# A change to a kernel

A Trainium2 kernel in raw Bass for eight cores. Each change is traced through the code before it is run; then its result is given, and at the end why.

## The kernel

This version passes the check below. Parts that the changes do not touch are left out, as marked.

~~~python
from contextlib import ExitStack
import numpy as np
import concourse.bass as bass
from concourse import mybir
F32 = mybir.dt.float32
F16 = mybir.dt.float16
BF16 = mybir.dt.bfloat16
U32 = mybir.dt.uint32
ALU = mybir.AluOpType
ACT = mybir.ActivationFunctionType
X_AXIS = mybir.AxisListType.X
CORES = 8
P = 128
N, D = 256, 128
T = N // P
# ... lines 16 to 24 left out
W_SCALE = 64.0
# ... lines 26 to 30 left out
RING = 4
class Steps:
    def __init__(self, sem):
        self.sem, self.n = sem, 0
    def inc(self, ins):
        ins.then_inc(self.sem, 1)
        self.n += 1
    def link(self, eng, ins):
        ins.then_inc(self.sem, 1)
        self.n += 1
# ... lines 41 to 47 stand in the diff
        st.inc(ins)
    dve.wait_ge(st.sem, st.n)
    for t in range(T):
# ... lines 51 to 56 stand in the diff
        nc.vector.tensor_scalar(k.xn[:, t, :], k.x[:, t, :], k.mv[:, t, 0:1], k.std[:, t:t + 1],
                                ALU.subtract, ALU.mult).then_inc(k.ln_xn, 1)
    for p in prep:
        p.vector(dve)
def ln_std(nc, k, act, i):
    act.wait_ge(k.ln_var, i + 1)
    nc.scalar.activation(k.std[:, :], k.mv[:, :, 1], ACT.Sqrt, bias=k.ln_eps[:, 0:1]).then_inc(k.ln_std, 1)
def warm_up(nc, k, products, bank=5):
    for _ in range(products):
        nc.tensor.matmul(k.ps[:, bank, :], k.shift_zeros[:, 0:P], k.shift_zeros[:, :], start=True, stop=True)
def ln_tensor(nc, k, pe, i, prep=(), after=None):
# ... lines 68 to 73 left out
    for t in range(T):
        pe.wait_ge(k.ln_xn, T * i + t + 1)
        nc.tensor.transpose(k.ps[:, 7, t * P:(t + 1) * P], k.xn[:, t, :], k.ident).then_inc(k.ln_tp, 1)
    if WARM_TURNED[i]:
        warm_up(nc, k, WARM_TURNED[i])
def ln_scalar(nc, k, act, i, prep=()):
# ... lines 80 to 83 left out
    act.wait_ge(k.ln_tp, T * (i + 1))
    nc.scalar.activation(k.xnT[:, :], k.ps[:, 7, 0:N], ACT.Copy).then_inc(k.ln_T, 1)
# ... lines 86 to 92 stand in the diff
        self.pieces = []
        for tag in ("l0f", "l1f", "l2f", "l3f"):
            cols = k.d[tag + "_up"].shape[1]
            for a in range(0, cols, PIECE):
                self.pieces.append((tag, a, min(PIECE, cols - a), k.up_at[tag] + a))
        self.first = {tag: [p[0] for p in self.pieces].index(tag) for tag in ("l0f", "l1f", "l2f", "l3f")}
    def whole(self, nc, sp, name, dst, src):
        sp.dma_start(dst[:, :], src).then_inc(self.s[name], 16)
    def piece(self, nc, sp, p):
        tag, a, n, _ = self.pieces[p]
# ... lines 103 to 116 stand in the diff
        _, _, n, at = self.pieces[p]
        pool.wait_ge(self.s_hi, p + 1)
        for part in range(parts):
            a, b = n * part // parts, n * (part + 1) // parts
# ... lines 121 to 134 stand in the diff
        for name, dst in (("l0f_aux", k.aux["l0f"]), ("l0f_dn", k.dn["l0f"]), ("l2x", k.w["l2x"])):
            self.whole(nc, sp, name, dst, d[name])
# ... lines 137 to 141 left out
        for name, dst in (("gating", k.gating), ("l2m", k.w["l2m"]), ("l3x", k.w["l3x"]), ("l1f_dn", k.dn["l1f"])):
# ... lines 143 to 151 left out
        sp.wait_ge(attentions[2].done, 1)
        attentions[3].place_keys(nc, sp)
def mlstm(nc, k, prep):
    NH, HD = 4, 32
    W3 = N + P
    SCALE = float(1.0 / np.sqrt(HD))
# ... lines 158 to 163 stand in the diff
    cT = [k.P32[:, i, 512:512 + W3] for i in range(2)]
# ... lines 165 to 178 stand in the diff
    out = k.ps[:, 4, 0:T * NH * (HD + 1)].rearrange("p (t h e) -> p t h e", t=T, h=NH)
    def tensor(pe):
        pe.wait_ge(k.s_fill, 1)
        warm_up(nc, k, WARM_UP)
        pe.wait_ge(L.s["early"], 16)
        pe.wait_ge(L.s["ctx"], 16)
        for t in range(T):
            ins = nc.tensor.transpose(k.ps[:, 5, t * P:(t + 1) * P], k.ctx[:, t, :], k.ident)
        ins.then_inc(s_ctp, 1)
        ln_tensor(nc, k, pe, 0)
        pe.wait_ge(s_wkv, 1)
        pe.wait_ge(s_ctx, 1)
        gates = k.ps[0:36, 6, 0:N]
        nc.tensor.matmul(gates, wg[:, 1, :], k.ctxT[:, :], start=True, stop=False)
        pe.wait_ge(k.ln_T, 1)
        nc.tensor.matmul(gates, wg[:, 0, :], k.xnT[:, :], start=False, stop=True).then_inc(s_g, 1)
        def scores(r):
# ... lines 196 to 198 left out
            nc.tensor.matmul(st[:, N:W3], k.ctxT[hs, P:N], k.xnT[hs, P:N], start=True, stop=True).then_inc(s_st, 1)
        def mask(r):
# ... lines 201 to 209 stand in the diff
            nc.tensor.matmul(out[:, 0, r, :], c[:, 0:P], Vm[:, 0, r, :], start=True, stop=True)
            nc.tensor.matmul(out[:, 1, r, :], c[:, P:N], Vm[:, 0, r, :], start=True, stop=False)
            nc.tensor.matmul(out[:, 1, r, :], c[:, N:W3], Vm[:, 1, r, :], start=False, stop=True).then_inc(s_o, 1)
        def turn(i, src):
# ... lines 214 to 216 left out
            ins.then_inc(s_tp, 1)
# ... lines 218 to 220 left out
        pe.wait_ge(s_mask, 1)
        for r in (0, 1, 3):
            mask(r)
        pe.wait_ge(s_a, 1)
        mask(2)
        turn(0, a_)
        pe.wait_ge(L.s["first_rows"], 16)
        pe.wait_ge(s_ntop, 1)
        log_decay(0)
# ... lines 230 to 244 stand in the diff
        act.wait_ge(s_ctp, 1)
        nc.scalar.activation(k.ctxT[:, :], k.ps[:, 5, 0:N], ACT.Copy).then_inc(s_ctx, 1)
        ln_scalar(nc, k, act, 0)
        nc.scalar.preload_act_table_set("natural_log_exp_and_others")
# ... lines 249 to 256 stand in the diff
        for r in range(NH):
            act.wait_ge(s_lg, r + 1)
            if r >= 2:
                act.wait_ge(s_c, r - 1)
# ... lines 261 to 279 stand in the diff
        ln_vector(nc, k, dve, 0)
        dve.wait_ge(L.s["early"], 16)
        nc.vector.tensor_tensor(wg[:, 1], wg[:, 1], wg[:, 2], ALU.add).then_inc(s_wkv, 1)
        nc.vector.memset(zero, 0.0)
        nc.vector.tensor_copy(k.identb[:, :], k.ident)
        dve.wait_ge(L.s["consts"], 16)
        dve.wait_ge(L.s["first"], 16)
        nc.vector.tensor_copy(k.cmask[:, :], k.mask).then_inc(s_mask, 1)
        nc.vector.tensor_scalar(rms, k.rms_w, 1.0, float(np.sqrt(HD)), ALU.add, ALU.mult)
        dve.wait_ge(s_g, 1)
        st.link(dve, nc.vector.tensor_scalar(f_min, k.ps[f_row, 6, 0:N], k.gate_b[f_row, 1:2], None, ALU.add))
        nc.vector.scalar_tensor_tensor(e1, f_min, -1.0, f_min, ALU.mult, ALU.min).then_inc(s_abs, 1)
        st.link(dve, nc.vector.tensor_scalar(f_min, f_min, 0.0, None, ALU.min))
        dve.wait_ge(s_soft, 1)
        st.link(dve, nc.vector.tensor_tensor(lf, f_min, soft, ALU.subtract))
        st.link(dve, nc.vector.tensor_tensor_scan(cs, lf, zero, 0.0, ALU.add, ALU.add))
        nc.vector.scalar_tensor_tensor(a_, k.ps[i_row, 6, 0:N], k.gate_b[i_row, 0:1], cs, ALU.add, ALU.subtract).then_inc(s_a, 1)
# ... lines 297 to 302 stand in the diff
        nc.vector.tensor_copy(k.small[:, 0:half], cols_psum[:, 0:half]).then_inc(s_cols, 1)
        dve.wait_ge(s_tp, 2)
        nc.vector.tensor_copy(k.small[:, half:2 * half], cols_psum[:, half:2 * half])
        for r in range(NH):
            dve.wait_ge(s_st, r + 1)
            dve.wait_ge(s_d, r + 1)
            if r >= 2:
# ... lines 310 to 326 stand in the diff
        st.link(dve, nc.vector.scalar_tensor_tensor(k.x[:, :, :], k.attn[:, :, :], k.tanh_g[:, 0:1], k.x[:, :, :], ALU.mult, ALU.add))
    return dict(tensor=tensor, scalar=scalar, gpsimd=pool, vector=vector)
class Feed:
    def __init__(self, nc, k, tag, ln, E, K, kind, router, bias=None, guard=None):
        self.nc, self.k, self.tag, self.ln, self.E, self.K, self.kind = nc, k, tag, ln, E, K, kind
        self.router, self.bias, self.guard = router, bias, guard
        self.s_xh, self.s_xl, self.s_logits, self.s_arg, self.s_exp, self.s_G = k.feed_sems
        self.at = ("l0f", "l1f", "l2f", "l3f").index(tag) + 1
        E, K = self.E, self.K
        cut = lambda at, n: k.misc[:, at:at + T * n].rearrange("p (t e) -> p t e", t=T)
        self.pick, self.left = cut(0, E + 8), cut(96, E + 8)
        self.raw, self.ex, self.mask, self.pm = [cut(192 + 64 * i, E) for i in range(4)]
        self.top, self.one = cut(448, 8), k.misc[:, 464:464 + T]
        self.logits = k.ps[:, 7, N:N + T * E].rearrange("p (t e) -> p t e", t=T)
    def inputs_scalar(self, act, prep=()):
        nc, k = self.nc, self.k
# ... lines 343 to 352 stand in the diff
    def logits_tensor(self, pe, ready, count):
        nc, k = self.nc, self.k
        pe.wait_ge(ready, count)
        for t in range(T):
            ins = nc.tensor.matmul(self.logits[:, t, :], k.xnT[:, t * P:(t + 1) * P], self.router, start=True, stop=True)
# ... lines 358 to 364 stand in the diff
    def pads_vector(self, dve):
        self.nc.vector.memset(self.pick[:, :, self.E:], BIG)
    def pick_vector(self, dve):
        nc, st, E, K = self.nc, self.k.dve_steps, self.E, self.K
        logits = self.pick[:, :, 0:E]
        dve.wait_ge(self.s_logits, self.at)
        if self.kind == "sigmoid":
            nc.vector.tensor_copy(self.raw, self.logits).then_inc(self.s_arg, 1)
        if self.bias is None:
            st.link(dve, nc.vector.tensor_copy(logits, self.logits))
        else:
            st.link(dve, nc.vector.tensor_tensor(logits, self.logits, self.bias.unsqueeze(1).to_broadcast([P, T, E]), ALU.add))
# ... lines 377 to 383 stand in the diff
            ins = nc.vector.match_replace(self.left[:, t, 0:E + 8 - K], self.top[:, t, :], self.pick[:, t, 0:E + 8 - K], -BIG)
        st.link(dve, ins)
        st.link(dve, nc.vector.tensor_tensor(self.mask, logits, self.left[:, :, 0:E], ALU.not_equal))
    def weigh_vector(self, dve, midway=None, scale=1.0):
        nc, k, st, E = self.nc, self.k, self.k.dve_steps, self.E
# ... lines 389 to 394 stand in the diff
        if self.kind == "softmax_all":
            nc.vector.tensor_tensor(pm, ex, self.mask, ALU.mult)
# ... lines 397 to 407 left out
        nc.vector.scalar_tensor_tensor(k.G[:, :, 0:E], pm, scale, by_token, ALU.mult, ALU.mult).then_inc(self.s_G, 1)
        dve.wait_ge(self.s_G, self.at)
    def up(self, pe, out, col):
        nc, k = self.nc, self.k
        at = k.up_at[self.tag] + col
# ... lines 413 to 419 stand in the diff
    f = Feed(nc, k, tag, ln, E, 2, "softmax_top", router)
    H = [k.P32[:, i, :].rearrange("p (f n) -> p f n", f=NF) for i in range(R)]
# ... lines 422 to 428 left out
    s_up, s_act, s_xb, s_R, s_var, s_rs, s_gtp, s_gT, s_beta = [k.sem(f"{tag}_{n}") for n in (
        "up", "hidden", "residual", "summed", "var", "rstd", "gates_tp", "gates_T", "beta")]
    s_dn, k.l0f_var = k.l0f_downs, s_var
    bank = lambda e, b: k.ps[:, b, 0:N]
    down = lambda e: k.ps[:, 4 + e % R, 0:N].rearrange("p (t d) -> p t d", t=T)
    def tensor(pe):
# ... lines 435 to 450 left out
        for e in range(E + 1):
# ... lines 452 to 457 left out
            if e == 2:
                pe.wait_ge(f.s_G, f.at)
# ... lines 460 to 462 left out
            if e == 3:
                pe.wait_ge(s_gT, 1)
                for t in range(T):
                    ins = nc.tensor.matmul(k.ps[:, 7, t * P:(t + 1) * P], gT[:, t * P:(t + 1) * P], beta[0:E, :], start=True, stop=True)
                ins.then_inc(s_beta, 1)
# ... lines 468 to 474 stand in the diff
                act.wait_ge(s_dn, e - R + 1)
            for b in range(NF):
                i = e * NF + b
                act.wait_ge(s_up, i + 1)
                nc.scalar.activation(H[e % R][:, b, :], k.ps[:, b, 0:N], ACT.Gelu, bias=b1[:, i:i + 1],
                                     scale=1.0 / W_SCALE).then_inc(s_act, 1)
                if i % 2:
                    L.make_hi(nc, act, 4 + i // 8, i // 2 % 4, 4)
            if e == 2:
                act.wait_ge(s_gtp, 1)
                nc.scalar.activation(gT, k.ps[0:E, 6, 0:N], ACT.Copy).then_inc(s_gT, 1)
        nc.scalar.preload_act_table_set("sqrt_and_others")
    def pool(pool):
        pool.wait_ge(L.s["l0f_aux"], 16)
        pool.wait_ge(k.ln_xn, T * (ln + 1))
        def residual(e):
            if e >= 2:
                pool.wait_ge(s_R, e - 1)
            nc.gpsimd.tensor_tensor(xb[e % 2], k.xn[:, :, :], b2[:, e * D:(e + 1) * D].unsqueeze(1).to_broadcast([P, T, D]),
                                    ALU.add).then_inc(s_xb, 1)
        residual(0)
        residual(1)
        for e in range(E):
            pool.wait_ge(s_var, e + 1)
# ... lines 499 to 513 stand in the diff
            nc.vector.tensor_tensor(Rs[e % 2], down(e), xb[e % 2], ALU.add).then_inc(s_R, 1)
            dve.wait_ge(s_R, e + 1)
# ... lines 516 to 521 left out
            nc.vector.tensor_scalar(frs[e % 2], fmv[e % 2][:, :, 1], 1e-6, None, ALU.add).then_inc(s_var, 1)
# ... lines 523 to 545 left out
    return dict(tensor=tensor, scalar=scalar, gpsimd=pool, vector=vector)
class Gated:
    LAGS = {"swiglu": (5, 4, 4), "gelu": (3, 2, 1), "relu2": (4, 4, 4)}
    def __init__(self, nc, k, tag, kind, gi, units, shared, feed, b1=None, b2=None, make=(), ln=None, src=None, done=None):
        self.done = done
        self.nc, self.k, self.tag, self.kind, self.gi, self.f = nc, k, tag, kind, gi, feed
        self.units, self.shared, self.b1, self.b2, self.make, self.ln, self.src = units, shared, b1, b2, make, ln, src
        self.ring = 2 if kind == "swiglu" else 4
# ... lines 554 to 558 left out
        self.at = ("l1f", "l2f", "l3f").index(tag) + 1
        flat = k.P32[:, :, :].rearrange("p a b -> p (a b)")
# ... lines 561 to 569 left out
        return sum(1 for v in range(u) if v not in self.shared)
# ... lines 571 to 580 left out
    def tensor(self, pe):
        nc, k, f, L, U = self.nc, self.k, self.f, self.k.loads, len(self.units)
# ... lines 583 to 633 left out
        k.loads.need(pe, self.tag, (max(b for _, bs in banks for b in bs) + 1) * P - 1)
# ... lines 635 to 639 left out
        for bank, blocks in banks:
# ... lines 641 to 652 left out
    def scalar(self, act):
# ... lines 654 to 656 left out
        for s in self.steps():
            if s < U:
                bank, n = self.banks(s)[0][0], self.cols(s)
# ... lines 660 to 683 left out
        for _, p in self.make:
# ... lines 685 to 712 left out
    def split_gates(self, dve):
        nc, k, st, E = self.nc, self.k, self.k.dve_steps, self.f.E
        G, hi, lo = k.G[:, :, 0:E], k.G2[:, :, 0:E], k.G2[:, :, 32:32 + E]
        st.link(dve, nc.vector.tensor_copy(hi, G))
        nc.vector.tensor_tensor(lo, G, hi, ALU.subtract).then_inc(self.s_parts, 1)
    def vector(self, dve):
        nc, k, f, st, U = self.nc, self.k, self.f, self.k.dve_steps, len(self.units)
        f.pick_vector(dve)
        early = 0
        if self.kind != "gelu":
# ... lines 723 to 726 left out
            early = 3
# ... lines 728 to 748 left out
def gated_stage(nc, k, ln, g, prep=()):
    def tensor(pe):
        ln_tensor(nc, k, pe, ln, prep)
        g.tensor(pe)
    def scalar(act):
        g.f.inputs_scalar(act, prep)
        g.scalar(act)
    def pool(pool):
        g.pool(pool)
    def vector(dve):
        ln_vector(nc, k, dve, ln, prep)
        g.f.pads_vector(dve)
        g.f.inputs_vector(dve)
        g.vector(dve)
    return dict(tensor=tensor, scalar=scalar, gpsimd=pool, vector=vector)
def values_psum(k, a, bank, t):
    return k.ps[:, bank, t * P:t * P + NHEAD * a.dv].rearrange("p (h e) -> p h e", e=a.dv)
def values_copy(nc, k, a, bank):
    for t in range(T):
# ... lines 768 to 775 stand in the diff
        nc, k, a = self.nc, self.k, self.a
        pe.wait_ge(k.loads.s[a.in_sem], 16)
        if self.groups:
            for g, out in self.groups:
                ins = nc.tensor.matmul(out, a.w["k"][:, g * P:(g + 1) * P], k.ctxT[:, :], start=True, stop=True)
        else:
            for t in range(T):
                out = k.ps[:, self.bank, t * P:(t + 1) * P]
                ins = nc.tensor.matmul(out, k.ctxT[:, t * P:(t + 1) * P], a.w["v"], start=True, stop=a.bias_v is None)
                if a.bias_v is not None:
                    ins = nc.tensor.matmul(out, k.ones[0:1, :], a.bias_v[0:1, :], start=False, stop=True)
# ... lines 787 to 793 stand in the diff
            if self.part:
                act.wait_ge(self.s_packed, 1)
# ... lines 796 to 803 left out
        ins.then_inc(self.s_hi, 1)
    def vector(self, dve):
# ... lines 806 to 812 stand in the diff
            hi = k.hi[:, 4 + g % 2, :]
            if a.bias is None:
                ins = nc.vector.scalar_tensor_tensor(a.K[:, g, :], hi, a.sign_k, kk, ALU.mult, ALU.add)
            else:
                ins = nc.vector.scalar_tensor_tensor(a.K[:, g, :], kk, a.bias[:, 4 + g:5 + g], hi, ALU.add, ALU.add)
        ins.then_inc(self.s_packed, 1)
class ContextChoice:
    def __init__(self, nc, k, a, biased, banks):
        self.nc, self.k, self.a, self.biased, self.banks = nc, k, a, biased, banks
        self.s_p, self.s_hi = k.sem("choice_projected"), k.sem("choice_hi")
        self.kv = k.ps[:, banks[1], 0:T * 16].rearrange("p (t e) -> p t e", t=T)
    def tensor(self, pe):
        nc, k, a = self.nc, self.k, self.a
        pe.wait_ge(k.loads.s[a.in_sem], 16)
        for t in range(T):
            nc.tensor.matmul(self.kv[:, t, :], k.ctxT[:, t * P:(t + 1) * P], a.w["kv"], start=True, stop=True)
        nc.tensor.matmul(k.ps[:, self.banks[0], 0:N], a.w["full"], k.ctxT[:, :], start=True, stop=True).then_inc(self.s_p, 1)
# ... lines 830 to 833 left out
    def scalar(self, act):
        nc, k = self.nc, self.k
        act.wait_ge(k.s_fill, 3)
        act.wait_ge(self.s_p, 1)
        for part in (0, 2):
            nc.scalar.activation(self.spread(part), self.keys(), ACT.Copy)
        nc.scalar.activation(k.Vc[:, :, 0, :], self.kv[:, :, 8:16], ACT.Copy).then_inc(self.s_hi, 1)
        nc.scalar.activation(k.choice[:, :], k.ps[:, self.banks[0], 0:N], ACT.Copy).then_inc(self.s_hi, 1)
    def vector(self, dve):
        nc, k = self.nc, self.k
        dve.wait_ge(self.s_hi, 1)
        nc.vector.tensor_tensor(self.spread(1), self.keys(), self.spread(0), ALU.subtract)
        nc.vector.tensor_tensor(k.Vc[:, :, 1, :], self.kv[:, :, 8:16], k.Vc[:, :, 0, :], ALU.subtract)
        for a in self.biased:
            dve.wait_ge(k.loads.s[a.in_sem], 16)
            nc.vector.tensor_scalar(a.signed[:, 0:4], a.bias[:, 0:4], a.sign_q, None, ALU.mult)
            nc.vector.tensor_scalar(a.signed[:, 4:8], a.bias[:, 4:8], a.sign_k, k.shift_rows, ALU.mult, ALU.add).then_inc(a.s_sb, 1)
class Attention:
# ... lines 852 to 854 left out
    def __init__(self, nc, k, n, tag, ln, kd, dv, scale, w, K, V, in_sem, keys, bias=None, bias_v=None, done=None):
        self.done, self.after = done, None
        self.nc, self.k, self.n, self.tag, self.ln, self.kd, self.dv, self.scale = nc, k, n, tag, ln, kd, dv, scale
# ... lines 858 to 882 left out
        self.attn = k.attn[:, :, 0:NHEAD * dv].rearrange("p t (h e) -> p t h e", h=NHEAD)
# ... lines 884 to 907 left out
        ins = nc.tensor.matmul(self.q_psum(g), self.w["q"][:, g * P:(g + 1) * P], k.xnT[:, :], start=True, stop=True)
# ... lines 909 to 962 left out
        at = 2 * (g % 2)
# ... lines 964 to 1096 left out
        nc, k, st = self.nc, self.k, self.k.dve_steps
# ... lines 1098 to 1113 left out
        nc, k, st, dv = self.nc, self.k, self.k.dve_steps, self.dv
# ... lines 1115 to 1139 left out
        ins = nc.vector.tensor_tensor(self.attn, self.O[:, :, :, 0:dv], self.rs.unsqueeze(3).to_broadcast([P, T, NHEAD, dv]), ALU.mult)
# ... lines 1141 to 1185 left out
    def choice_vector(self, dve):
        nc, k, st = self.nc, self.k, self.k.dve_steps
        top = k.small[:, 64:80].rearrange("p (t j) -> p t j", t=T)
# ... lines 1189 to 1202 left out
def attention_stage(nc, k, a, add, prep=(), pieces=(), after=None):
    def tensor(pe):
        ln_tensor(nc, k, pe, a.ln, prep, after)
        a.tensor(pe)
    def scalar(act):
        ln_scalar(nc, k, act, a.ln, prep)
        a.scalar(act)
# ... lines 1210 to 1214 left out
    def vector(dve):
        ln_vector(nc, k, dve, a.ln, prep)
        a.vector(dve)
        k.dve_steps.link(dve, nc.vector.scalar_tensor_tensor(k.x[:, :, :], k.attn[:, :, :], k.tanh_g[:, add:add + 1], k.x[:, :, :],
                                                             ALU.mult, ALU.add))
    return dict(tensor=tensor, scalar=scalar, gpsimd=pool, vector=vector)
def projected_attention_stage(nc, k, a, add, w_out, later, prep=()):
    s_at = a.done
    s_tp, s_T, s_o = [k.sem(f"{a.tag}_{n}") for n in ("attn_tp", "attn_T", "projected")]
    def tensor(pe):
        ln_tensor(nc, k, pe, a.ln, prep)
        a.tensor(pe)
        warm_up(nc, k, WARM_OUT[0])
        pe.wait_ge(s_at, 1)
        for t in range(T):
            ins = nc.tensor.transpose(k.ps[:, 0, t * P:(t + 1) * P], k.attn[:, t, :], k.ident)
        ins.then_inc(s_tp, 1)
        warm_up(nc, k, WARM_OUT[1])
        pe.wait_ge(s_T, 1)
        for t in range(T):
            ins = nc.tensor.matmul(k.ps[:, 1, t * P:(t + 1) * P], k.attnT[:, t * P:(t + 1) * P], w_out, start=True, stop=True)
        ins.then_inc(s_o, 1)
    def scalar(act):
        ln_scalar(nc, k, act, a.ln, prep)
        a.scalar(act)
        act.wait_ge(s_tp, 1)
        nc.scalar.activation(k.attnT[:, :], k.ps[:, 0, 0:N], ACT.Copy).then_inc(s_T, 1)
# ... lines 1242 to 1244 left out
    def vector(dve):
        ln_vector(nc, k, dve, a.ln, prep)
        a.vector(dve)
        dve.wait_ge(s_o, 1)
        k.dve_steps.link(dve, nc.vector.scalar_tensor_tensor(k.x[:, :, :], k.ps[:, 1, 0:N].rearrange("p (t d) -> p t d", t=T),
                                                             k.tanh_g[:, add:add + 1], k.x[:, :, :], ALU.mult, ALU.add))
    return dict(tensor=tensor, scalar=scalar, gpsimd=pool, vector=vector)
class Latent:
    def __init__(self, nc, k, a, w_out, b_out):
        self.nc, self.k, self.a, self.w_out, self.b_out = nc, k, a, w_out, b_out
        self.s_at = a.done
        self.s_tp, self.s_T, self.s_o, self.s_out = [k.sem(f"{a.tag}_{n}") for n in ("attn_tp", "attn_T", "projected", "tokens_T")]
        self.rows = NHEAD * a.dv
def latent_stage(nc, k, lat, g, prep=()):
    a, rows = lat.a, lat.rows
    def tensor(pe):
        ln_tensor(nc, k, pe, a.ln, prep)
        a.tensor(pe)
        warm_up(nc, k, WARM_OUT[0])
        pe.wait_ge(lat.s_at, 1)
        for t in range(T):
            ins = nc.tensor.transpose(k.ps[0:rows, 0, t * P:(t + 1) * P], k.attn[:, t, 0:rows], k.ident)
        ins.then_inc(lat.s_tp, 1)
        warm_up(nc, k, WARM_OUT[1])
        pe.wait_ge(lat.s_T, 1)
        nc.tensor.matmul(k.ps[:, 1, 0:N], lat.w_out[0:rows, :], k.attnT[0:rows, :], start=True, stop=True).then_inc(lat.s_o, 1)
        g.tensor(pe)
    def scalar(act):
        ln_scalar(nc, k, act, a.ln, prep)
        a.scalar(act)
        act.wait_ge(lat.s_tp, 1)
        nc.scalar.activation(k.attnT[0:rows, :], k.ps[0:rows, 0, 0:N], ACT.Copy).then_inc(lat.s_T, 1)
        act.wait_ge(lat.s_o, 1)
        nc.scalar.activation(k.xh[:, :], k.ps[:, 1, 0:N], ACT.Identity, bias=lat.b_out).then_inc(g.f.s_xh, 1)
        nc.scalar.activation(k.xnT[:, :], k.ps[:, 1, 0:N], ACT.Identity, bias=lat.b_out).then_inc(lat.s_out, 1)
        g.scalar(act)
    def pool(pool):
        g.pool(pool)
    def vector(dve):
        ln_vector(nc, k, dve, a.ln, prep)
        a.vector(dve)
        g.f.pads_vector(dve)
        dve.wait_ge(lat.s_out, 1)
# ... lines 1288 to 1294 stand in the diff
L1X = dict(q=512, k=512, v=D, router=32, router_b=32)
L2X = dict(q=512, kv=16, full=D, out=D)
# ... lines 1297 to 1300 left out
    out, at = {}, 0
# ... lines 1302 to 1305 left out
def program(nc, d, out):
    with ExitStack() as ctx:
        k = Ctx()
        k.d = d
        def sb(name, shape, dt=F32):
            return ctx.enter_context(nc.sbuf_tensor(name, shape, dt))
        k.sem = lambda name: ctx.enter_context(nc.semaphore(name))
        k.x, k.xn, k.ctx, k.attn = [sb(n, [P, T, D]) for n in ("x", "xn", "ctx", "attn")]
# ... lines 1314 to 1316 left out
        k.early = sb("early", [P, sum(EARLY.values())])
# ... lines 1318 to 1327 stand in the diff
        packs = dict(l1x=L1X, l2x=L2X, l2m=L2M, l3x=L3X)
        k.w = {n: sb("w_" + n, [P, sum(spec.values())]) for n, spec in packs.items()}
# ... lines 1330 to 1332 left out
        k.w_hi, k.w_lo = [sb(n, [P, cols["l0f"][0] + cols["l1f"][0]], F16) for n in ("w_hi", "w_lo")]
        downs = sb("w_down", [P, cols["l0f"][1] + cols["l1f"][1]])
        k.up_at, k.dn, at = {}, {}, [0, 0]
# ... lines 1336 to 1338 left out
        at = [0, 0]
# ... lines 1340 to 1342 left out
        k.ring = sb("ring", [P, RING, PIECE])
# ... lines 1344 to 1350 left out
        k.PH_f32, k.PL_f32 = [b[:, :, :].rearrange("p a b -> p (a b)").bitcast(F32) for b in (k.PH, k.PL)]
        V4 = k.PH_f32[:, 4 * N:8 * N].rearrange("p (t h e) -> p t h e", t=T, h=NHEAD)
        k.signed = sb("signed", [P, 16])
        k.G, k.G2 = sb("G", [P, T, 32]), sb("G2", [P, T, 64], F16)
        k.GT2, k.GTf = sb("GT2", [P, N], F16), sb("GTf", [8, N])
# ... lines 1356 to 1362 stand in the diff
        k.l0f_downs, k.s_done, k.s_stored = k.sem("l0f_down"), k.sem("x_done"), k.sem("stored")
        k.dve_steps, k.act_steps = Steps(k.sem("dve_steps")), Steps(k.sem("act_steps"))
        k.feed_sems = [k.sem("feed_" + n) for n in ("x_hi", "x_lo", "logits", "exp_arg", "exp", "gates")]
        k.gated_sems = [k.sem("gated_" + n) for n in ("gate_parts", "gates_tp", "gates_T")]
        k.attention_sems = [k.sem("att_" + n) for n in ("proj", "proj_hi", "packed", "max_scores", "maxima", "shifts", "turned",
# ... lines 1368 to 1371 left out
        att = [Attention(nc, k, 0, "l1x", 2, 8, 8, float(1 / np.sqrt(8.0)), w["l1x"], context_keys, V8, "l1x", "ctx"),
               Attention(nc, k, 1, "l2x", 4, 8, 8, float(1 / np.sqrt(8.0)), w["l2x"], None, V1, "l2x", "chosen", done=k.sem("l2x_attn")),
               Attention(nc, k, 2, "l2m", 5, 4, 4, 0.5, w["l2m"], own_keys, V4, "l2m", "own", bias=w["l2m"]["bias"],
                         bias_v=w["l2m"]["bias_v"], done=k.sem("l2m_attn")),
               Attention(nc, k, 3, "l3x", 6, 8, 8, float(1 / np.sqrt(128.0)), w["l3x"], context_keys, V8, "l3x", "ctx", bias=w["l3x"]["bias"],
                         bias_v=w["l3x"]["bias_v"])]
        att[3].after = att[0]
# ... lines 1379 to 1382 left out
        gated = [Gated(nc, k, "l1f", "swiglu", 3, pairs(0, 36), (0, 1), feed[0], ln=3,
                       make=list(zip((4, 6, 8, 10, 12, 13, 14, 15, 16), range(l1 + 4, len(k.loads.pieces))))),
# ... lines 1385 to 1393 stand in the diff
                  latent_stage(nc, k, latent, gated[1], late[2:3]), attention_stage(nc, k, att[3], 6), gated_stage(nc, k, 7, gated[2])]
        with nc.Block() as block:
            @block.sync
            def _(sp):
                k.loads.sync(nc, sp, att)
                for t in range(T):
                    sp.wait_ge(k.s_done, t + 1)
                    sp.dma_start(out[t * P:(t + 1) * P, :], k.x[:, t, :]).then_inc(k.s_stored, 16)
                sp.wait_ge(k.s_stored, 16 * T)
            @block.tensor
            def _(pe):
# ... lines 1405 to 1407 left out
            def _(act):
# ... lines 1409 to 1411 left out
            def _(dve):
                for stage in stages:
# ... lines 1414 to 1420 stand in the diff
                nc.gpsimd.memset(k.mhalf[:, :], -0.5)
                nc.gpsimd.memset(k.Kc[:, :, :].rearrange("p t n -> p (t n)").bitcast(F32), 0.0)
# ... lines 1423 to 1426 left out
                nc.gpsimd.memset(Vm[:, :, :, 32:33], 1.0).then_inc(k.s_fill, 1)
                pool.wait_ge(k.s_fill, 2)
                nc.gpsimd.memset(k.Kc[:, :, :].rearrange("p t (j r) -> p (t j) r", r=BLK)[:, :, 0:2], SHIFT)
                nc.gpsimd.memset(k.KZ[:, :, :, :].rearrange("p g j n -> p (g j n)").bitcast(F32), 0.0).then_inc(k.s_fill, 1)
                for stage in stages:
                    stage["gpsimd"](pool)
def joined(spec, parts):
    a = np.zeros((P, sum(spec.values())), np.float32)
    at = 0
    for name, width in spec.items():
        part = parts[name]
# ... lines 1438 to 1440 left out
def layouts(i):
# ... lines 1442 to 1453 left out
    gate_w, gate_b = np.zeros((P, 3, 36), np.float32), np.zeros((P, 2), np.float32)
# ... lines 1455 to 1459 left out
    head_row = np.zeros((4, 4, P), np.float32)
    head_row[np.arange(4), np.arange(4)] = 1.0
    row = np.arange(P) % BLK
# ... lines 1463 to 1471 stand in the diff
    o["consts"] = joined(CONSTS, dict(
# ... lines 1473 to 1476 left out
    for part in range(2):
        one_hot[32 * part + np.arange(32), np.arange(32)] = 1.0
    o["gating"] = np.concatenate([one_hot.reshape(P, -1), np.eye(P, dtype=np.float16)], 1)
    first = lambda a: f(a).transpose(1, 0, 2).reshape(D, -1)
# ... lines 1481 to 1522 left out
~~~

## The check

Each version is built for the chip and then run in the instruction-level simulator with its race detector on. The run must end, and the outputs must be finite and agree with the reference within bounds. A version can fail by a data race, a semaphore race, a deadlock, NaN or inf, wrong values, a read of memory that it has not written, or a refusal by the build. The simulator fills memory that was never written with NaN and refuses most reads of bytes that still belong to an earlier tile.

## Change 1, to the kernel above

~~~diff
--- before.py
+++ after.py
@@ -41,7 +41,7 @@
         eng.wait_ge(self.sem, self.n)
 class Ctx:
     pass
-def ln_vector(nc, k, dve, i, prep=()):
+def ln_vector(nc, k, dve, i, prep=(), packs=()):
     st = k.dve_steps
     for t in range(T):
         ins = nc.vector.bn_stats(k.stats[:, t, :], k.x[:, t, :])
@@ -51,6 +51,8 @@
         ins = nc.vector.bn_aggr(k.mv[:, t, :], k.stats[:, t, :])
     ins.then_inc(k.ln_var, 1)
     dve.wait_ge(k.ln_var, i + 1)
+    for p in packs:
+        p.vector(dve)
     dve.wait_ge(k.ln_std, i + 1)
     st.link(dve, nc.vector.reciprocal(k.std[:, :], k.std[:, :]))
     for t in range(T):
@@ -86,7 +88,7 @@
 class Loads:
     def __init__(self, nc, k):
         self.k = k
-        self.s = {n: k.sem("in_" + n) for n in ("x", "early", "ctx", "first", "first_rows", "consts", "l0f_aux", "l0f_dn", "l1x", "l1f_dn", "gating", "l2x",
+        self.s = {n: k.sem("in_" + n) for n in ("tanh_in", "x", "early", "ctx", "first", "first_rows", "consts", "l0f_aux", "l0f_dn", "l1x", "l1f_dn", "gating", "l2x",
                                                 "l2m", "l3x", "l2f_dn", "l3f_dn")}
         self.s_piece = [k.sem(f"in_piece{i}") for i in range(RING)]
         self.s_hi, self.s_lo = k.sem("piece_hi"), k.sem("piece_lo")
@@ -103,14 +105,15 @@
         if p >= RING:
             sp.wait_ge(self.s_lo, p - RING + 1)
         sp.dma_start(self.k.ring[:, p % RING, 0:n], self.k.d[tag + "_up"][:, a:a + n]).then_inc(self.s_piece[p % RING], 16)
-    def make_hi(self, nc, act, p, part=0, parts=1):
+    def make_hi(self, nc, act, p, part=0, parts=1, scale=True):
         _, _, n, at = self.pieces[p]
         if part == 0:
             act.wait_ge(self.s_piece[p % RING], 16 * (p // RING + 1))
         a, b = n * part // parts, n * (part + 1) // parts
         piece = self.k.ring[:, p % RING, a:b]
-        nc.scalar.activation(self.k.w_hi[:, at + a:at + b], piece, ACT.Copy, scale=W_SCALE)
-        ins = nc.scalar.activation(piece, piece, ACT.Copy, scale=W_SCALE)
+        ins = nc.scalar.activation(self.k.w_hi[:, at + a:at + b], piece, ACT.Copy, scale=W_SCALE)
+        if scale:
+            ins = nc.scalar.activation(piece, piece, ACT.Copy, scale=W_SCALE)
         if part == parts - 1:
             ins.then_inc(self.s_hi, 1)
     def make_lo(self, nc, pool, p, parts=1):
@@ -121,14 +124,23 @@
             ins = nc.gpsimd.tensor_tensor(self.k.w_lo[:, at + a:at + b], self.k.ring[:, p % RING, a:b], self.k.w_hi[:, at + a:at + b],
                                           ALU.subtract)
         ins.then_inc(self.s_lo, 1)
+    def scale_lo(self, nc, dve, p):
+        _, _, n, at = self.pieces[p]
+        dve.wait_ge(self.s_hi, p + 1)
+        nc.vector.scalar_tensor_tensor(self.k.w_lo[:, at:at + n], self.k.ring[:, p % RING, 0:n], W_SCALE, self.k.w_hi[:, at:at + n],
+                                       ALU.mult, ALU.subtract).then_inc(self.s_lo, 1)
     def need(self, pe, tag, col):
         pe.wait_ge(self.s_lo, self.first[tag] + col // PIECE + 1)
     def sync(self, nc, sp, attentions):
         k, d = self.k, self.k.d
+        self.whole(nc, sp, "tanh_in", k.tanh_in, d["tanh_in"])
         sp.dma_start(k.x[:, :, :], d["x"].rearrange("(t p) d -> p t d", p=P)).then_inc(self.s["x"], 16)
         self.whole(nc, sp, "early", k.early, d["early"])
         sp.dma_start(k.ctx[:, :, :], d["ctx"].rearrange("(t p) d -> p t d", p=P)).then_inc(self.s["ctx"], 16)
-        for name, dst in (("first", k.first), ("first_rows", k.first_rows), ("consts", k.consts), ("l1x", k.w["l1x"])):
+        self.whole(nc, sp, "first", k.first, d["first"])
+        sp.wait_ge(k.s_eps, 1)
+        sp.dma_start(k.first_rows[0:4, :], d["first_rows"]).then_inc(self.s["first_rows"], 16)
+        for name, dst in (("consts", k.consts), ("l1x", k.w["l1x"])):
             self.whole(nc, sp, name, dst, d[name])
         for p in range(RING):
             self.piece(nc, sp, p)
@@ -158,6 +170,7 @@
     i_row, f_row = slice(0, NH), slice(32, 32 + NH)
     f_min, soft, lf, cs, a_, top, m_, em = [k.PL_f32[0:NH, n * N:(n + 1) * N] for n in range(8)]
     e1, ntop, zero = [k.PH_f32[0:NH, n * N:(n + 1) * N] for n in range(3)]
+    rows = k.PH_f32[:, N:2 * N]
     wg = k.gate_w.rearrange("p (c n) -> p c n", c=3)
     wide = k.P32[:, 0, :]
     dT = [k.P32[:, i, 0:W3] for i in range(2)]
@@ -165,14 +178,15 @@
     Vm = k.P32[:, 2, 0:T * NH * (HD + 1)].rearrange("p (t h e) -> p t h e", t=T, h=NH)
     sq = k.P32[:, 3, 0:N].rearrange("p (t e) -> p t e", t=T)
     rms = k.P32[:, 3, N:N + D]
+    squares = sq.rearrange("p t (h e) -> p t h e", h=NH)
     cols = k.small[:, 0:4 * NH].rearrange("p (i t r) -> p i t r", i=2, t=T)
     aT, emT = cols[:, 0], cols[:, 1]
     n_ = k.small[:, 16:16 + T * NH].rearrange("p (t h) -> p t h", t=T)
     ss = k.small[:, 32:32 + T * NH]
-    s_ctp, s_ctx, s_wkv, s_mask, s_g, s_a, s_abs, s_soft, s_top, s_em, s_ntop, s_tp, s_cols, s_v, s_st, s_lg, s_d, s_c, s_o, s_ss, s_rs = [
+    s_ctp, s_ctx, s_wkv, s_mask, s_g, s_a, s_abs, s_soft, s_top, s_em, s_ntop, s_tp, s_cols, s_v, s_st, s_lg, s_d, s_c, s_o, s_sq, s_ss, s_rs = [
         k.sem("l0x_" + n) for n in ("ctx_tp", "ctxT", "kv_gates", "mask", "gates", "a", "abs_f", "softplus", "m", "exp_m", "neg_top",
                                     "gate_tp", "gate_cols", "values", "scores", "logdecay", "decay", "weighted", "out",
-                                    "squares", "rstd")]
+                                    "squares", "square_sums", "rstd")]
     L = k.loads
     lg_bank = lambda r: k.ps[:, 4 + r, :]
     cols_psum = k.ps[:, 0, 400:400 + 4 * NH]
@@ -201,9 +215,9 @@
             nc.tensor.matmul(lg_bank(r)[:, 0:W3], k.identb[:, :], k.cmask[:, :], start=True, stop=False, skip_group_check=True)
         def log_decay(r):
             lg = lg_bank(r)
-            sel = k.head_row[0:NH, r * P:(r + 1) * P]
-            nc.tensor.matmul(lg[:, 0:N], sel, ntop, start=False, stop=False, skip_group_check=True)
-            nc.tensor.matmul(lg[:, N:W3], sel, ntop[:, P:N], start=False, stop=True, skip_group_check=True).then_inc(s_lg, 1)
+            sel = k.head_row[:, r * P:(r + 1) * P]
+            nc.tensor.matmul(lg[:, 0:N], sel, rows, start=False, stop=False, skip_group_check=True)
+            nc.tensor.matmul(lg[:, N:W3], sel, rows[:, P:N], start=False, stop=True, skip_group_check=True).then_inc(s_lg, 1)
         def weigh(r):
             pe.wait_ge(s_c, r + 1)
             c = cT[r % 2]
@@ -230,15 +244,19 @@
         pe.wait_ge(s_em, 1)
         pe.wait_ge(s_cols, 1)
         turn(1, em)
-        log_decay(1)
+        for r in range(1, NH):
+            log_decay(r)
         pe.wait_ge(s_v, 1)
         for r in range(NH):
             weigh(r)
-            if r + 2 < NH:
-                log_decay(r + 2)
-        prep.tensor(pe)
+            if r:
+                warm_up(nc, k, 1, 4 + r)
+        for p in prep:
+            p.tensor(pe)
     def scalar(act):
         st = k.act_steps
+        act.wait_ge(L.s["tanh_in"], 16)
+        nc.scalar.activation(k.tanh_g[:, :], k.tanh_in[:, :], ACT.Tanh).then_inc(k.s_tanh, 1)
         nc.scalar.preload_act_table_set("sqrt_and_others")
         act.wait_ge(k.s_eps, 1)
         ln_std(nc, k, act, 0)
@@ -249,8 +267,8 @@
         act.wait_ge(s_abs, 1)
         st.link(act, nc.scalar.activation(e1, e1, ACT.Exp))
         nc.scalar.activation(soft, e1, ACT.Ln, bias=1.0).then_inc(s_soft, 1)
-        nc.scalar.preload_act_table_set("exp_and_others")
-        nc.scalar.activation(k.tanh_g[:, :], k.g_all, ACT.Tanh).then_inc(k.s_tanh, 1)
+        L.make_hi(nc, act, 0)
+        L.make_hi(nc, act, 1, scale=False)
         act.wait_ge(s_top, 1)
         nc.scalar.activation(em, m_, ACT.Exp, scale=-1.0).then_inc(s_em, 1)
         act.wait_ge(s_cols, 1)
@@ -261,19 +279,22 @@
             lg = lg_bank(r)
             nc.scalar.activation(dT[r % 2][:, 0:N], lg[:, 0:N], ACT.Exp, bias=aT[:, 0, r:r + 1])
             nc.scalar.activation(dT[r % 2][:, N:W3], lg[:, N:W3], ACT.Exp, bias=aT[:, 1, r:r + 1]).then_inc(s_d, 1)
-            if r:
-                L.make_hi(nc, act, r - 1)
-        L.make_hi(nc, act, NH - 1)
         nc.scalar.preload_act_table_set("sqrt_and_others")
+        L.make_hi(nc, act, 2, scale=False)
+        act.wait_ge(s_o, NH)
+        nc.scalar.activation(squares, out[:, :, :, 0:HD], ACT.Square).then_inc(s_sq, 1)
+        L.make_hi(nc, act, 3, 0, 2, scale=False)
+        act.wait_ge(s_ss, 1)
+        nc.scalar.activation(ss, ss, ACT.Sqrt).then_inc(s_rs, 1)
+        L.make_hi(nc, act, 3, 1, 2, scale=False)
         act.wait_ge(L.s["consts"], 16)
-        prep.scalar(act)
+        for p in prep:
+            p.scalar(act)
     def pool(pool):
         pool.wait_ge(L.s["ctx"], 16)
         nc.gpsimd.tensor_copy(Vm[:, :, :, 0:HD], k.ctx[:, :, :].rearrange("p t (h e) -> p t h e", h=NH)).then_inc(s_v, 1)
-        for p in range(2):
-            L.make_lo(nc, pool, p)
-        pool.wait_ge(s_ss, 1)
-        nc.gpsimd.tensor_tensor(ss, ss, k.mhalf[:, 0:T * NH], ALU.pow).then_inc(s_rs, 1)
+        pool.wait_ge(s_lg, 1)
+        L.make_lo(nc, pool, 0)
     def vector(dve):
         st = k.dve_steps
         dve.wait_ge(L.s["x"], 16)
@@ -297,6 +318,7 @@
         dve.wait_ge(s_a, 1)
         st.link(dve, nc.vector.tensor_tensor_scan(top, a_, a_, -3e38, ALU.max, ALU.max))
         nc.vector.tensor_tensor(m_, cs, top, ALU.add).then_inc(s_top, 1)
+        dve.wait_ge(k.s_fill, 1)
         nc.vector.tensor_scalar(ntop, top, -1.0, None, ALU.mult).then_inc(s_ntop, 1)
         half = 2 * NH
         dve.wait_ge(s_tp, 1)
@@ -310,17 +332,18 @@
                 dve.wait_ge(s_o, r - 1)
             nc.vector.scalar_tensor_tensor(cT[r % 2], k.ps[:, r, 0:W3], SCALE, dT[r % 2], ALU.mult, ALU.mult).then_inc(s_c, 1)
         dve.wait_ge(s_o, NH)
+        summed = out[:, :, :, 0:HD]
+        at = k.attn[:, :, :].rearrange("p t (h e) -> p t h e", h=NH)
+        flat = n_.rearrange("p t h -> p (t h)")
         st.link(dve, nc.vector.tensor_tensor(n_, out[:, :, :, HD], emT, ALU.max))
         st.link(dve, nc.vector.tensor_scalar(n_, n_, 1e-6, None, ALU.add))
-        st.link(dve, nc.vector.reciprocal(n_, n_))
-        at = k.attn[:, :, :].rearrange("p t (h e) -> p t h e", h=NH)
-        st.link(dve, nc.vector.tensor_tensor(at, out[:, :, :, 0:HD], n_.unsqueeze(3).to_broadcast([P, T, NH, HD]), ALU.mult))
-        st.link(dve, nc.vector.tensor_tensor(sq, k.attn[:, :, :], k.attn[:, :, :], ALU.mult))
+        nc.vector.scalar_tensor_tensor(flat, flat, HD * 1e-6, flat, ALU.mult, ALU.mult)
+        dve.wait_ge(s_sq, 1)
         st.link(dve, nc.vector.tensor_reduce(ss, sq.rearrange("p t (h e) -> p (t h) e", e=HD), X_AXIS, ALU.add))
-        nc.vector.tensor_scalar(ss, ss, HD * 1e-6, None, ALU.add).then_inc(s_ss, 1)
-        st.link(dve, nc.vector.tensor_tensor(k.attn[:, :, :], k.attn[:, :, :], rms.unsqueeze(1).to_broadcast([P, T, D]), ALU.mult))
-        prep.vector(dve)
+        nc.vector.tensor_tensor(ss, ss, flat, ALU.add).then_inc(s_ss, 1)
+        nc.vector.tensor_tensor(at, summed, rms.rearrange("p (h e) -> p h e", h=NH).unsqueeze(1).to_broadcast([P, T, NH, HD]), ALU.mult)
         dve.wait_ge(s_rs, 1)
+        st.link(dve, nc.vector.reciprocal(ss, ss))
         r4 = ss.rearrange("p (t h) -> p t h", h=NH).unsqueeze(3).to_broadcast([P, T, NH, HD])
         st.link(dve, nc.vector.tensor_tensor(at, at, r4, ALU.mult))
         dve.wait_ge(k.s_tanh, 1)
@@ -343,10 +366,13 @@
         for p in prep:
             p.scalar(act)
         ln_std(nc, k, act, self.ln)
+        self.turned_scalar(act)
+    def turned_scalar(self, act):
+        nc, k = self.nc, self.k
         act.wait_ge(k.ln_tp, T * (self.ln + 1))
         nc.scalar.activation(k.xh[:, :], k.ps[:, 7, 0:N], ACT.Copy).then_inc(self.s_xh, 1)
         nc.scalar.activation(k.xnT[:, :], k.ps[:, 7, 0:N], ACT.Copy).then_inc(k.ln_T, 1)
-        nc.scalar.preload_act_table_set("exp_and_others")
+        nc.scalar.preload_act_table_set("gelu_and_others" if self.kind == "softmax_top" else "exp_and_others")
     def inputs_vector(self, dve):
         dve.wait_ge(self.k.ln_T, self.ln + 1)
         self.nc.vector.tensor_tensor(self.k.xl[:, :], self.k.xnT[:, :], self.k.xh[:, :], ALU.subtract).then_inc(self.s_xl, 1)
@@ -358,7 +384,9 @@
         ins.then_inc(self.s_logits, 1)
     def exp_scalar(self, act):
         act.wait_ge(self.s_arg, self.at)
-        if self.kind == "sigmoid":
+        if self.kind == "softmax_top":
+            self.nc.scalar.activation(self.ex, self.ex, ACT.Tanh).then_inc(self.s_exp, 1)
+        elif self.kind == "sigmoid":
             self.nc.scalar.activation(self.ex, self.raw, ACT.Exp, scale=-1.0).then_inc(self.s_exp, 1)
         else:
             self.nc.scalar.activation(self.ex, self.ex, ACT.Exp).then_inc(self.s_exp, 1)
@@ -377,7 +405,12 @@
         for t in range(T):
             ins = nc.vector.max(self.top[:, t, :], logits[:, t, :])
         st.link(dve, ins)
-        if self.kind != "sigmoid":
+        if self.kind == "softmax_top":
+            nc.vector.tensor_tensor(self.one, self.top[:, :, 0], self.top[:, :, 1], ALU.subtract)
+            st.link(dve, nc.vector.tensor_tensor(self.ex, logits, self.top[:, :, 0:1].to_broadcast([P, T, E]), ALU.subtract))
+            nc.vector.scalar_tensor_tensor(self.ex, self.one.unsqueeze(2).to_broadcast([P, T, E]), 0.5, self.ex,
+                                           ALU.mult, ALU.add).then_inc(self.s_arg, 1)
+        elif self.kind != "sigmoid":
             nc.vector.tensor_tensor(self.ex, logits, self.top[:, :, 0:1].to_broadcast([P, T, E]), ALU.subtract).then_inc(self.s_arg, 1)
         st.link(dve, nc.vector.memset(self.top[:, :, K:8], BIG))
         for t in range(T):
@@ -389,6 +422,11 @@
         one, ex, pm = self.one, self.ex, self.pm
         by_token = one.unsqueeze(2).to_broadcast([P, T, E])
         dve.wait_ge(self.s_exp, self.at)
+        if self.kind == "softmax_top":
+            st.link(dve, nc.vector.scalar_tensor_tensor(pm, ex, 1.0, self.mask, ALU.add, ALU.mult))
+            nc.vector.tensor_scalar(k.G[:, :, 0:E], pm, 0.5 * scale, None, ALU.mult).then_inc(self.s_G, 1)
+            dve.wait_ge(self.s_G, self.at)
+            return
         if self.kind == "sigmoid":
             st.link(dve, nc.vector.tensor_scalar(ex, ex, 1.0, None, ALU.add))
             st.link(dve, nc.vector.reciprocal(ex, ex))
@@ -413,7 +451,7 @@
         for n, (w, x) in enumerate(((k.w_hi, k.xh), (k.w_lo, k.xh), (k.w_hi, k.xl))):
             ins = nc.tensor.matmul(out, w[:, at:at + P], x[:, :], start=(n == 0), stop=(n == 2))
         return ins
-def normed_experts(nc, k, ln, prep=()):
+def normed_experts(nc, k, ln, prep=(), packs=()):
     tag, E, NF, R = "l0f", 8, 4, 2
     a, L = k.aux[tag], k.loads
     router, b1, gamma, b2, beta = a[:, 0:8], a[:, 8:40], a[:, 40:1064], a[:, 1064:2088], a[:, 2088:2216]
@@ -468,7 +506,10 @@
             if e:
                 downs(e - 1)
     def scalar(act):
-        f.inputs_scalar(act, prep)
+        ln_std(nc, k, act, ln)
+        for p in prep:
+            p.scalar(act)
+        f.turned_scalar(act)
         f.exp_scalar(act)
         for e in range(E):
             if e >= R:
@@ -499,15 +540,18 @@
             nc.gpsimd.tensor_tensor(frs[e % 2], frs[e % 2], k.mhalf[:, 0:T], ALU.pow).then_inc(s_rs, 1)
             if e + 2 < E:
                 residual(e + 2)
-            if e in (0, 1, 3, 5):
-                L.make_lo(nc, pool, 2 + (e + 1) // 2)
+            if e in (3, 5):
+                L.make_lo(nc, pool, 4 + (e - 3) // 2)
     def vector(dve):
         st = k.dve_steps
-        ln_vector(nc, k, dve, ln, prep)
+        ln_vector(nc, k, dve, ln, prep, packs)
         f.pads_vector(dve)
         f.inputs_vector(dve)
         f.pick_vector(dve)
         f.weigh_vector(dve)
+        dve.wait_ge(L.s_lo, 1)
+        for p in range(1, RING):
+            L.scale_lo(nc, dve, p)
         def stats(e):
             dve.wait_ge(s_dn, e + 1)
             dve.wait_ge(s_xb, e + 1)
@@ -768,8 +812,9 @@
         ins = nc.scalar.activation(a.V[:, t, :, 0:a.dv], values_psum(k, a, bank, t), ACT.Copy)
     return ins
 class ContextKeys:
-    def __init__(self, nc, k, a, part, bank):
+    def __init__(self, nc, k, a, part, bank, place=None):
         self.nc, self.k, self.a, self.part, self.bank = nc, k, a, part, bank
+        self.place = part if place is None else place
         self.s_p, self.s_hi, self.s_packed = a.key_sems[:3]
         self.groups = [(g, k.ps[:, bank, c:c + N]) for g, c in ((2 * part, 0), (2 * part + 1, N))] if part < 2 else None
     def tensor(self, pe):
@@ -787,7 +832,7 @@
         ins.then_inc(self.s_p, 1)
     def scalar(self, act):
         nc, k, a = self.nc, self.k, self.a
-        act.wait_ge(self.s_p, self.part + 1)
+        act.wait_ge(self.s_p, self.place + 1)
         if self.groups:
             if a.bias is not None:
                 act.wait_ge(a.s_sb, 1)
@@ -806,7 +851,7 @@
         nc, k, a = self.nc, self.k, self.a
         if not self.groups:
             return
-        dve.wait_ge(self.s_hi, self.part + 1)
+        dve.wait_ge(self.s_hi, self.place + 1)
         if a.after is not None:
             dve.wait_ge(a.after.s_place, a.PLACED)
         for g, kk in self.groups:
@@ -1288,7 +1333,7 @@
         nc.vector.tensor_tensor(k.xl[:, :], k.xnT[:, :], k.xh[:, :], ALU.subtract).then_inc(g.f.s_xl, 1)
         g.vector(dve)
     return dict(tensor=tensor, scalar=scalar, gpsimd=pool, vector=vector)
-EARLY = dict(ident=P, gates=8, gate_w=3 * 36, gate_b=2)
+EARLY = dict(ident=P, gate_w=3 * 36, gate_b=2)
 FIRST = dict(rms=D, mask=N + P)
 FIRST_ROWS = dict(head_row=4 * P)
 CONSTS = dict(signs=4, shift=1, iota=N)
@@ -1318,10 +1363,9 @@
         k.consts, k.ones = sb("consts", [P, sum(CONSTS.values())]), sb("ones", [1, P])
         k.Qs, k.hi = sb("Qs", [P, GROUPS, N], F16), sb("hi", [P, GROUPS + 2, N], F16)
         k.first = k.hi[:, :, :].rearrange("p g n -> p (g n)").bitcast(F32)[:, 0:sum(FIRST.values())]
-        k.first_rows = k.Qs[:, :, :].rearrange("p g n -> p (g n)").bitcast(F32)[0:4, 0:sum(FIRST_ROWS.values())]
+        k.first_rows = k.Qs[:, :, :].rearrange("p g n -> p (g n)").bitcast(F32)[:, 0:sum(FIRST_ROWS.values())]
         e = {**views(k.early, EARLY), **views(k.consts, CONSTS), **views(k.first, FIRST), **views(k.first_rows, FIRST_ROWS)}
-        k.ident, k.g_all, k.gate_w, k.gate_b, k.rms_w, k.mask, k.head_row = [e[n] for n in (
-            "ident", "gates", "gate_w", "gate_b", "rms", "mask", "head_row")]
+        k.ident, k.gate_w, k.gate_b, k.rms_w, k.mask, k.head_row = [e[n] for n in ("ident", "gate_w", "gate_b", "rms", "mask", "head_row")]
         k.signs, k.shift_rows, k.iota = e["signs"], e["shift"], e["iota"]
         k.gating = sb("gating", [P, 33 * P], F16)
         k.one_hot, k.identh = k.gating[:, 0:32 * P], k.gating[:, 32 * P:33 * P]
@@ -1356,7 +1400,7 @@
         k.misc, k.small, k.idx_i = sb("misc", [P, 480]), sb("small", [P, 128]), sb("idx_i", [P, T * 8], U32)
         k.cmask = k.Qaug[:, :, :].rearrange("p r n -> p (r n)").bitcast(BF16)[:, 0:N + P]
         k.identb, k.tanh_g, k.mhalf = sb("identb", [P, P], BF16), sb("tanh_g", [P, 8]), sb("minus_half", [P, 8])
-        k.ln_eps = sb("ln_eps", [P, 1])
+        k.ln_eps, k.tanh_in = sb("ln_eps", [P, 1]), sb("tanh_in", [P, 8])
         k.ps = ctx.enter_context(nc.psum_tensor("ps", [P, 8, 512], F32))
         k.ln_var, k.ln_std, k.ln_xn, k.ln_tp, k.ln_T = [k.sem("ln_" + n) for n in ("var", "std", "xn", "tp", "T")]
         k.s_fill, k.s_tanh, k.s_eps = [k.sem(n) for n in ("fill", "tanh", "eps")]
@@ -1385,9 +1429,9 @@
                  Gated(nc, k, "l2f", "gelu", 5, [(e,) for e in range(8)], (), feed[1], b1=w["l2m"]["b1"],
                        b2=w["l2m"]["b2"][0:8, :], src=latent),
                  Gated(nc, k, "l3f", "relu2", 7, [(0,)] + pairs(1, 9), (0,), feed[2], ln=7, done=k.s_done)]
-        early = [ContextKeys(nc, k, att[0], part, (1, 2, 0)[part]) for part in range(3)]
+        early = [ContextKeys(nc, k, att[0], part, (1, 2, 0)[part], place) for place, part in enumerate((2, 0, 1))]
         late = [ContextKeys(nc, k, att[3], part, (1, 1, 0)[part]) for part in range(3)]
-        stages = [mlstm(nc, k, early[0]), normed_experts(nc, k, 1, early[1:]),
+        stages = [mlstm(nc, k, early[0:2]), normed_experts(nc, k, 1, early[2:], early[1:2]),
                   attention_stage(nc, k, att[0], 2, [ContextChoice(nc, k, att[1], att[2:], (0, 1))], (6, 7), k.l0f_var),
                   gated_stage(nc, k, 3, gated[0], late[0:1]),
                   projected_attention_stage(nc, k, att[1], 4, w["l2x"]["out"], att[2], late[1:2]),
@@ -1414,7 +1458,9 @@
                     stage["vector"](dve)
             @block.gpsimd
             def _(pool):
+                nc.gpsimd.memset(k.first_rows, 0.0)
                 nc.gpsimd.memset(k.ln_eps[:, :], LN_EPS).then_inc(k.s_eps, 1)
+                nc.gpsimd.memset(k.PH_f32[:, N:2 * N], 0.0)
                 nc.gpsimd.memset(k.shift_zeros.bitcast(F32), 0.0).then_inc(k.s_fill, 1)
                 nc.gpsimd.memset(k.ones[:, :], 1.0)
                 nc.gpsimd.memset(k.GT2[:, :].bitcast(F32), 0.0)
@@ -1463,9 +1509,9 @@
     signs = np.zeros((P, 4), np.float32)
     for n, (kd, lo) in enumerate(((8, 2), (8, 1), (4, 2), (4, 1))):
         signs[:, n] = np.where((row >= 2 + lo * kd) & (row < 2 + (lo + 1) * kd), -1.0, np.where((row < 2) & (lo == 1), 1.0, 0.0))
+    o["tanh_in"] = np.repeat(np.stack([f(i["g_xattn"]), f(i["g_ffn"])], 1).reshape(1, 8), P, 0)
     o["early"] = joined(EARLY, dict(
-        ident=np.eye(P), gates=np.repeat(np.stack([f(i["g_xattn"]), f(i["g_ffn"])], 1).reshape(1, 8), P, 0),
-        gate_w=gate_w.reshape(P, -1), gate_b=gate_b))
+        ident=np.eye(P), gate_w=gate_w.reshape(P, -1), gate_b=gate_b))
     o["first"] = joined(FIRST, dict(
         rms=np.repeat(np.tile(f(i["L0_xattn_rms_scale"]), 4).reshape(1, D), P, 0),
         mask=np.concatenate([tri, np.zeros((P, P)), tri], 1)))
~~~

### Trace

1. The hunks in order:
- `ln_vector` gains `packs`, run after the `ln_var` wait.
- `Loads` gains semaphore `tanh_in`. `make_hi` gains `scale`. `scale_lo` puts `w_lo` work on the vector queue.
- `sync` loads `tanh_in` first and `first_rows[0:4]` after `s_eps`.
- `mlstm`: full-height `rows` and `head_row`. All `log_decay` calls come before `weigh`. Warm-up products go to banks 5 to 7. There is a list of preps. RMS is done through Square, Sqrt and reciprocal with new `s_sq`.
- `Feed`: `softmax_top` goes through Tanh, with an early return in `weigh_vector`.
- `normed_experts`: `ln_std` before prep, `packs`, `scale_lo` for pieces 1 to 3, Pool lows for 4 and 5 only.
- `ContextKeys` gains `place`. The order is parts 2, 0, 1 on banks 0, 1, 2.
- `EARLY` loses `gates`. A `tanh_in` tile, two Pool memsets and host data are added.

2. Do `packs` or the part order close a cycle? `early` is part 2 (place 0), part 0 (place 1), part 1 (place 2). PE and ACT run the first two at the end of `mlstm`, giving `s_p` = 2 and `s_hi` = 2. DVE in stage 1 waits `s_hi` >= 2, packs part 0 and raises `s_packed` to 1. ACT in stage 1 issues `ln_std` first (needs `ln_var` 2, raised before the pack), then part 1, waiting `s_p` >= 3 and `s_packed` >= 1. DVE then waits `ln_std` 2, normalises, and waits `s_hi` >= 3. Each wait is fed by an earlier item on the other queue. `hi[:, 4 + g % 2]` is reused only after `s_packed` 1, so the two slots are safe. The attention's own waits on these semaphores are left out; each total still ends where it did.

3. Is bank 0 free when part 2 is projected inside `mlstm`? DVE reads it for `cols_psum` and for score 0. PE reaches the prep after `weigh(3)`, which waits `s_c` >= 4; those reads precede on the in-order vector queue. Bank 1 is covered by the same count. ACT reads banks 0 and 1 before it raises the layer-1 `s_xh`. The up-projection waits are left out, but `up` reads `k.xh`, which follows those reads on ACT. The home of `V8` is left out, so its aliasing cannot be traced.

4. Are the reordered `log_decay` calls safe? Heads 1, 2, 3 write banks 5, 6, 7, whose masks are already there: `mask(2)` follows `s_a`, the last DVE read of the gates in bank 6. `out` lies in bank 4, and `weigh(0)` waits `s_c` 1, hence `s_d` 1, so ACT has read bank 4. The start flag in `weigh` clears only bank 4. Warm-up after `weigh(r)` clears bank 4+r. For r=1 this follows `s_c` >= 2, so ACT finished bank 5; r=3 follows `s_c` >= 4 for bank 7. Closed.

5. Who writes rows 4 to 127 of the wide operands? `memset(k.first_rows, 0.0)` precedes the `ln_eps` memset that raises `s_eps`. Each Q7 core takes its instructions in order and completion needs all eight, so `s_eps` covers both. The DMA into rows 0:4 waits for it. The view is 4·256 fp16 = 512 fp32 wide, equal to `4 * P`. `PH_f32[:, N:2 * N]` is zeroed before the `s_fill` increment; DVE waits `s_fill` before `ntop`, and PE waits `s_ntop`. `e1` and `zero` occupy columns 0:N and 2N:3N, disjoint. Zero rows leave the product unchanged.

6. Pieces. ACT makes highs 0, 1, 2, 3 in order; piece 3 has two parts and increments only at the second. Only piece 0 is scaled in place; Pool lowers it, `s_lo` = 1. DVE waits that, then `scale_lo` 1, 2, 3 computes ring·64 − hi after `s_hi` 2, 3, 4, so `s_lo` becomes 2, 3, 4. Pool at e=3 gives 4+0 = 4, and at e=5 gives 4+1 = 5, the same pieces as before. Can Pool's increment to 5 overtake DVE's? Pool passes `s_var` >= 4 first, raised by DVE after `scale_lo(3)`, so no. Ring slot 1 is refilled after `s_lo` >= 2, which follows both its readers. PE for later experts waits on `s_lo`; DVE needs logits and `s_exp` before it, and its other waits there (layer norm, context keys, `s_lo` 1 and the highs) need nothing from a later expert, so no cycle appears.

7. RMS algebra. Formerly h = out/n, then h·rms·(Σh² + 32e-6)^-0.5. Multiplying through by n gives out·rms / sqrt(Σout² + 32e-6·n²). `flat` becomes n²·32e-6, and `ss` adds it to the sum of squares. ACT takes Sqrt after `s_ss`, and DVE takes the reciprocal after `s_rs`. The `flat` write has no increment, but the linked `tensor_reduce` behind it completes later on the same in-order engine before `ss` is added. The unlinked write of `at` is likewise covered by the linked reciprocal. `squares` is `P32[:, 3, 0:N]`, clear of `rms` at N:N+D. The values agree.

8. Bank 4 has a new reader. ACT waits `s_o` NH and reads `out[:, :, :, 0:HD]`; DVE waits the same count and reads `out[:, :, :, HD]`. Nothing orders these two. As an ordinary data race this closes, since both only read. The Trainium skill (PSUM page) states that ScalarE and VectorE reads in one bank and quadrant collide on silicon, even in disjoint columns. Whether the simulator's detector counts two reads does not follow from the printed lines. This stays open. The later `tensor_tensor(at, summed, ...)` is behind `s_sq` and cannot meet Square.

9. Does Tanh give the top-two softmax? With d = top0 − top1, `ex` is x − top0 + d/2: d/2 for the first, −d/2 for the second. (1 + tanh(±d/2))·0.5 is sigmoid(±d). `one` is written before the linked `ex`, so the following op reads finished bytes. `mask` removes the rest. The early return still raises and awaits `s_G`. Kinds of the other feeds are left out; for l0f K is 2.

10. Tanh at the start runs after `tanh_in` 16 and raises `s_tanh` once. Its tile, semaphore and host entry all exist by name. No set is preloaded before it, yet the ScalarE page says the back end places a load where an activation needs one. The same covers Tanh beside the gelu set. Square and Sqrt follow the sqrt preload. Storage grows by 32 bytes per partition, less the 8 fp32 columns dropped from `early`.

11. Can the waits of `mlstm` lock? ACT: pieces 0 and 1 (SP needs only `s_eps`), `s_top`, the heads, piece 2, `s_o`, `s_ss`. DVE: `s_o`, `s_sq`, `s_rs`. PE waits on neither `s_sq` nor `s_rs`. Pool waits `s_lg` 1 and `s_hi` 1, while `s_v` was raised earlier. No loop. The removed Pool `pow` took its `s_ss` wait along; Pool's next stage still waits `ln_xn`.

12. Weighing: counts, algebra and zero fill close. The riskiest new access is the ACT read of bank 4 beside DVE's; as a data race it closes because `nc.scalar.activation(squares, out[:, :, :, 0:HD], ...)` writes only SBUF. The read-read bank collision is the remaining risk, with unseen aliases of `V8` behind it. The forecast is a pass.

Verdict before the run: it passes the check (chance of passing: 69 in 100).

### Result

The version failed with a data race.

~~~text
PsumBankConflict: PSUM bank conflict (core 0): Activation READ(ps) and the earlier DVE READ(ps) both use PSUM bank 4, partitions 0-31, and nothing orders them: the earlier instruction is DVE instruction #28 and engine Activation is only synchronized with DVE instructions through #27.
Prior Instruction I-2537 : DVE TensorTensor wait:S[l0x_out]>=4 out=[dt.float32@small_set+16:[[128, 128], [1, 8]]] in=[dt.float32@ps_set+2080:[[4096, 128], [33, 8]], dt.float32@small_set+8:[[128, 128], [1, 8]]] op=AluOpType.max  update:S[dve_steps]++1
Current Instruction I-1987 : ACT Activation wait:S[l0x_out]>=4 out=[dt.float32@P32_set+3072:[[4096, 128], [1, 256]]] in=[dt.float32@ps_set+2048:[[4096, 128], [33, 8], [1, 32]], 0, 1, 0] func=ActivationFunctionType.Square  update:S[l0x_squares]++1
~~~

## Trying a fix

Step 8's open point: Activation's `Square` (I-1987) and DVE's `max` (I-2537, DVE #28) both read bank 4 behind only `l0x_out` >= 4. The repair must order them; moving `dve.wait_ge(s_sq, 1)` before the `max` reuses an existing increment.

~~~diff
--- before.py
+++ after.py
@@ -336,8 +336,8 @@
         at = k.attn[:, :, :].rearrange("p t (h e) -> p t h e", h=NH)
         flat = n_.rearrange("p t h -> p (t h)")
+        dve.wait_ge(s_sq, 1)
         st.link(dve, nc.vector.tensor_tensor(n_, out[:, :, :, HD], emT, ALU.max))
         st.link(dve, nc.vector.tensor_scalar(n_, n_, 1e-6, None, ALU.add))
         nc.vector.scalar_tensor_tensor(flat, flat, HD * 1e-6, flat, ALU.mult, ALU.mult)
-        dve.wait_ge(s_sq, 1)
         st.link(dve, nc.vector.tensor_reduce(ss, sq.rearrange("p t (h e) -> p (t h) e", e=HD), X_AXIS, ALU.add))
         nc.vector.tensor_tensor(ss, ss, flat, ALU.add).then_inc(s_ss, 1)
~~~

Both DVE reads of bank 4, the `max` and the later product into `at`, now follow the completed `Square`. ACT reaches `Square` after piece 2 and `s_o` 4, neither of which needs a later DVE instruction, so no wait cycle arises. Counts and space stay as they were. The remaining risk is a second fault hidden behind this one, in the reordered context keys, the lows moved to DVE or the left-out aliases of `V8`. Chance of passing: 80 in 100.

The patched version passed the check.

The pass confirms that DVE's `max` behind `s_sq` removes the reported conflict, and shows no second fault; the patched version was not run on a chip. The patch cures the fault. It gives up the overlap of the `max`, the 1e-6 add and the `flat` product with `Square`, and with ACT's high of piece 2 queued ahead of it. Making ACT wait for the `max` would order the same pair.

## Why change 1 failed

The deciding rule is in the Trainium skill's PSUM page: two different engines among TensorE, ScalarE and VectorE that access one bank × quadrant at the same time collide, a ScalarE read against a VectorE read included, even in disjoint columns. The check enforces it for reads.

Before the change, DVE alone read `out`, and it formed the squares from `k.attn` in SBUF, so its queue order kept these reads apart.

A run of the failing version on a chip could go wrong: the page measured status 1004 and wrong data for colliding reads. Whether these two reads overlap in a given execution is not known.

The trace in hindsight. Step 8 found the exact pair and cited the collision rule, yet left open whether the detector counts two reads. The check's list does not settle that, but the cited page counts reads against reads, so the unordered pair was a hazard on the chip whatever the detector did.

Step 12 closed the pair as a data race "because `nc.scalar.activation(squares, out[:, :, :, 0:HD], ...)` writes only SBUF", named the read-read collision as the remaining risk, and still forecast a pass. That forecast was the false step. That `Square` writes only SBUF rules out a write to bank 4, but not a collision of two reads there. The two waits on `s_o` at `NH`, the view `out = k.ps[:, 4, ...]` and the page's rule were enough to find the fault before the run.

To carry over. When a change adds a PSUM access or moves one to another engine, list every access by the other engines among TensorE, ScalarE and VectorE to the same bank × 32-partition quadrant, reads and disjoint columns included, and find what orders each pair. A matmul count that releases two engines does not order them against each other.
